# A change to a kernel

A Trainium2 kernel in raw Bass. Each change is traced through the code before it is run; then its result is given, and at the end why.

## The reference

~~~python
import numpy as np
import jax
import jax.numpy as jnp
def _softmax(x, axis=-1):
    return jax.nn.softmax(x, axis=axis)
def _gelu(x):
    return jax.nn.gelu(x, approximate=True)
def _silu(x):
    return jax.nn.silu(x)
def _sigmoid(x):
    return jax.nn.sigmoid(x)
def _layernorm(x, axis=-1, eps=1e-05):
    m = jnp.mean(x, axis=axis, keepdims=True)
    v = jnp.var(x, axis=axis, keepdims=True)
    return (x - m) / jnp.sqrt(v + eps)
def _scatter_add(tgt, idx, src, axis=0):
    return tgt.at[idx].add(src)
def _segment_sum(src, seg, n):
    return jax.ops.segment_sum(src, seg, n)
kernel_name = 'mk_adj_ffn_d1_adj_r2_10da6a'
def setup_inputs(seed: int=0):
    np.random.seed(seed)
    _w = jnp.asarray
    def _rec_inputs():
        import jax
        import jax.numpy as jnp
        _gk = jax.random.key(seed)
        x = -0.0002928 + 1 * jax.random.normal(jax.random.fold_in(_gk, 1), (128, 64, 128), jnp.float32)
        _a = jax.random.bernoulli(jax.random.fold_in(_gk, 2), 0.125, (64, 64))
        _a = jnp.logical_or(_a, jnp.swapaxes(_a, -1, -2))
        _a = jnp.logical_or(_a, jnp.eye(64, dtype=bool))
        adj = _a.astype(jnp.int32)
        return (x, adj)
    x, adj = _rec_inputs()
    def _L0_gnn_setup():
        import jax, jax.numpy as jnp
        import numpy as np
        ALPHA = 0.2
        key = jax.random.key(seed)
        k1, k2, k3, k4 = jax.random.split(key, 4)
        B, N, Din, Dout = (8, 1024, 128, 128)
        h = jax.random.normal(k1, (B, N, Din), dtype=jnp.float32)
        adj = jax.random.randint(k2, (N, N), 0, 2, dtype=jnp.int32)
        w_bound = float(np.sqrt(6.0 / (Din + Dout)))
        a_bound = float(np.sqrt(6.0 / (2 * Dout + 1)))
        W = jax.random.uniform(k3, (Din, Dout), dtype=jnp.float32, minval=-w_bound, maxval=w_bound)
        a = jax.random.uniform(k4, (2 * Dout, 1), dtype=jnp.float32, minval=-a_bound, maxval=a_bound)
        return {'h': h, 'adj': adj, 'W': W, 'a': a}
    _L0_gnn_all = _L0_gnn_setup()
    _L0_gnn_in = {k: v for k, v in _L0_gnn_all.items() if k in ('W', 'a')}
    del _L0_gnn_all
    def _L0_ffn_setup():
        import jax, jax.numpy as jnp
        import numpy as np
        B, S, D, H, E, K = (8, 4096, 128, 512, 8, 2)
        key = jax.random.key(seed)
        ks = jax.random.split(key, 7)
        s_in = 1.0 / np.sqrt(D)
        s_hid = 1.0 / np.sqrt(H)
        return {'x': jax.random.normal(ks[0], (B, S, D), dtype=jnp.float32), 'Wg': jax.random.uniform(ks[1], (E, D), jnp.float32, -s_in, s_in), 'bg': jax.random.uniform(ks[2], (E,), jnp.float32, -s_in, s_in), 'W1': jax.random.uniform(ks[3], (E, H, D), jnp.float32, -s_in, s_in), 'b1': jax.random.uniform(ks[4], (E, H), jnp.float32, -s_in, s_in), 'W2': jax.random.uniform(ks[5], (E, D, H), jnp.float32, -s_hid, s_hid), 'b2': jax.random.uniform(ks[6], (E, D), jnp.float32, -s_hid, s_hid)}
    _L0_ffn_all = _L0_ffn_setup()
    _L0_ffn_in = {k: v for k, v in _L0_ffn_all.items() if k in ('Wg', 'bg', 'W1', 'b1', 'W2', 'b2')}
    del _L0_ffn_all
    return {'x': x, 'adj': adj, 'L0_gnn_W': _L0_gnn_in['W'], 'L0_gnn_a': _L0_gnn_in['a'], 'L0_ffn_Wg': _L0_ffn_in['Wg'], 'L0_ffn_bg': _L0_ffn_in['bg'], 'L0_ffn_W1': _L0_ffn_in['W1'], 'L0_ffn_b1': _L0_ffn_in['b1'], 'L0_ffn_W2': _L0_ffn_in['W2'], 'L0_ffn_b2': _L0_ffn_in['b2']}
def reference(x, adj, L0_gnn_W, L0_gnn_a, L0_ffn_Wg, L0_ffn_bg, L0_ffn_W1, L0_ffn_b1, L0_ffn_W2, L0_ffn_b2):
    import jax
    import jax.numpy as jnp
    def _L0_gnn_ref(h, adj, W, a):
        import jax, jax.numpy as jnp
        import numpy as np
        ALPHA = 0.2
        Wh = jnp.matmul(h, W)
        D = W.shape[1]
        e_src = jnp.matmul(Wh, a[:D])
        e_dst = jnp.matmul(Wh, a[D:])
        e = e_src + jnp.swapaxes(e_dst, 1, 2)
        e = jnp.where(e > 0, e, ALPHA * e)
        mask = (adj > 0)[None, :, :]
        e = jnp.where(mask, e, -jnp.inf)
        alpha_w = jax.nn.softmax(e, axis=-1)
        h_prime = jnp.matmul(alpha_w, Wh)
        return jax.nn.elu(h_prime)
    def _L0_ffn_ref(x, Wg, bg, W1, b1, W2, b2):
        import jax, jax.numpy as jnp
        import numpy as np
        B, S, D, H, E, K = (8, 4096, 128, 512, 8, 2)
        gate_scores = jnp.einsum('bsd,ed->bse', x, Wg) + bg
        topk_scores, topk_idx = jax.lax.top_k(gate_scores, K)
        topk_probs = jax.nn.softmax(topk_scores, axis=-1)
        combine = jnp.sum(topk_probs[..., None] * jax.nn.one_hot(topk_idx, E, dtype=x.dtype), axis=-2)
        out = jnp.zeros_like(x)
        for e in range(E):
            h = jax.nn.relu(jnp.einsum('bsd,hd->bsh', x, W1[e]) + b1[e])
            y = jnp.einsum('bsh,dh->bsd', h, W2[e]) + b2[e]
            out = out + combine[..., e:e + 1] * y
        return out
    x = x + _L0_gnn_ref(_layernorm(x, axis=-1), adj, L0_gnn_W, L0_gnn_a)
    x = x + _L0_ffn_ref(_layernorm(x, axis=-1), L0_ffn_Wg, L0_ffn_bg, L0_ffn_W1, L0_ffn_b1, L0_ffn_W2, L0_ffn_b2)
    return x
_drawn_inputs = setup_inputs
def setup_inputs(seed=0):
    import zlib
    import numpy as np
    out = dict(_drawn_inputs(seed))
    spreads = {}
    factors = {'L0_ffn_b1': 4.006, 'L0_ffn_b2': 3.186}
    for name, (base, spread) in spreads.items():
        noise = np.random.default_rng([zlib.crc32(name.encode()), seed]).standard_normal(out[name].shape)
        drawn = base * np.exp(spread * noise) if base else spread * noise
        out[name] = jnp.asarray(drawn.astype(out[name].dtype))
    for name, factor in factors.items():
        out[name] = (out[name] * factor).astype(out[name].dtype)
    return out
~~~

## The kernel

This version passes the check below. Parts that the changes do not touch are left out, as marked.

~~~python
import concourse.bass as bass
from concourse import mybir
from contextlib import ExitStack
F32 = mybir.dt.float32
F32R = mybir.dt.float32r
BF16 = mybir.dt.bfloat16
I32 = mybir.dt.int32
U32 = mybir.dt.uint32
ALU = mybir.AluOpType
ACT = mybir.ActivationFunctionType
AX = mybir.AxisListType.X
P = 128
NODES = 64
TOKENS = 128 * NODES
D = 128
H = 512
E = 8
SUB = 4
GROUP = SUB * P
GROUPS = TOKENS // GROUP
HC = H // P
WEIGHT, ID = D, D + 1
ROW = D + 2
CAP = TOKENS + GROUP
EPS = 1e-5
SLOPE = 0.2
AHEAD = 4
BATCHES = [slice(0, 1), slice(1, AHEAD)]
BATCH = AHEAD - 1
FULL = TOKENS // GROUP
BUFS = 4
QUADS = 7
POOL_SUMS = 4
FILL_STEP, FILL_NORM, FILL_TABLE = 3, 8, 45
EARLY_SUMS = 6
STAGES = 5
MASKED = -1e30
META = 4
FIRST = 1
HIGH, LOW = 9, 10
C_IDENT = 0
C_BEFORE = C_IDENT + P
C_EXPERT = C_BEFORE + P
C_BASE = C_EXPERT + 2 * SUB * E
C_TOKEN = C_BASE + SUB * E
C_PAD = C_TOKEN + 2 * SUB
C_FULL = C_PAD + SUB
C_END = C_FULL + FULL
def shape_constants(np):
    c = np.zeros((P, C_END), np.float32)
    c[:, C_IDENT:C_IDENT + P] = np.eye(P)
    c[:, C_BEFORE:C_BEFORE + P] = np.triu(np.ones((P, P)), 1)
    c[:, C_EXPERT:C_BASE] = np.tile(np.arange(E), 2 * SUB)
    c[:, C_BASE:C_TOKEN] = np.tile(np.arange(E) * CAP, SUB)
    for k in range(2):
        c[:, C_TOKEN + k * SUB:C_TOKEN + (k + 1) * SUB] = (np.arange(P)[:, None] * SUB + np.arange(SUB)[None, :]
                                                           + k * TOKENS - GROUP)
    c[:, C_PAD:C_FULL] = 2 * TOKENS + np.arange(P)[:, None] * SUB + np.arange(SUB)[None, :]
    c[:, C_FULL:C_END] = GROUP * (np.arange(FULL) + 1)
    return c
def gnn_moe_kernel(nc, x, adj, w, wt, a, wg_t, bg, w1_t, b1_t, w2_t, b2_t, consts, out):
    ctx = ExitStack()
    with ctx:
        def sb(name, shape, dt=F32):
            return ctx.enter_context(nc.sbuf_tensor(name, shape, dt))
        def sem(name):
            return ctx.enter_context(nc.semaphore(name))
        slots = nc.dram_tensor("expert_slots", [E * CAP, ROW], F32, kind="Internal").ap()
        moe_rows = nc.dram_tensor("moe_rows", [2 * TOKENS + GROUP, D], F32, kind="Internal").ap()
        moe_groups = moe_rows[0:2 * TOKENS, :].rearrange("(k g p s) d -> k g p (s d)", k=2, s=SUB, p=P)
        x_groups = x.rearrange("(g s p) d -> g p s d", s=SUB, p=P)
        out_groups = out.rearrange("(g s p) d -> g p s d", s=SUB, p=P)
        cst = sb("cst", [P, C_END])
        ident = cst[:, C_IDENT:C_IDENT + P]
        expert_no = cst[:, C_EXPERT:C_BASE].rearrange("p (k s e) -> p k s e", k=2, s=SUB)
        ident_b = sb("ident_b", [P, P], BF16)
        before_b = sb("before_b", [P, P], BF16)
        ones_b = sb("ones_b", [P, P], BF16)
        log_v = sb("log_v", [P, BATCH, SUB])
        root = sb("root", [P, BATCH, SUB])
# ... lines 81 to 100 left out
        pad_rows = sb("pad_rows", [P, SUB, ROW])
# ... lines 102 to 145 left out
        slot_p = sb("slot_p", [P, 2, SUB, E])
        slot_i = [sb(f"slot_i{q}", [P, 2 * SUB], I32) for q in range(2)]
        token_f = sb("token_f", [P, 2, SUB])
        count_f = sb("count_f", [P, GROUPS + 1, E])
        count_i = sb("count_i", [P, E], I32)
        blocks_f = sb("blocks_f", [P, E])
        blocks_i = sb("blocks_i", [P, E], I32)
        blocks_r = sb("blocks_r", [P, E])
        blocks_m = sb("blocks_m", [P, E])
        ones8 = sb("ones8", [P, E])
        until_f = sb("until_f", [P, E])
        until_i = sb("until_i", [P, E + 2], I32)
        late_f = sb("late_f", [P, GROUPS // 2 - 1])
        late_i = sb("late_i", [P, GROUPS // 2 - 1], I32)
        pairs_f = sb("pairs_f", [P, 1])
        short = sb("short", [P, FULL, 2, GROUPS // 2])
        due_f = sb("due_f", [P, FULL, 2])
        due_i = sb("due_i", [P, FULL, 2], I32)
        xs = sb("xs", [P, SUB, ROW])
        xh = sb("xh", [P, GROUP], F32R)
        xl = sb("xl", [P, GROUP], F32R)
        meta = sb("meta", [P, META, SUB, 2])
        hr = [v[:, :, :].rearrange("p s d -> p (s d)") for v in (z, score, prob, prob_t)]
        hh = sb("hh", [P, HC, GROUP], F32R)
        hl = sb("hl", [P, HC, GROUP], F32R)
        yb = sb("yb", [P, GROUP])
        ys = [hrelu, hexp, u, xn1]
        ysi = [sb(f"ysi{b}", [P, SUB], I32) for b in range(BUFS)]
        def moe_in(k, g):
            free = E if k == 0 else E - 1
            home = ((w1_raw, w2_raw), (w1_hi, w1_lo, w2_hi))[k][g // free][:, g % free]
            return home.bitcast(F32) if len(home.shape) == 2 else home.bitcast(F32).rearrange("p c d -> p (c d)")
        bank = [ctx.enter_context(nc.psum_tensor(f"bank{n}", [P, 512], F32)) for n in range(8)]
# ... lines 179 to 260 left out
        slotp_ok = sem("slotp_ok")
        token_ok = sem("token_ok")
        slot_ok = sem("slot_ok")
        base_ok = sem("base_ok")
        count_ok = sem("count_ok")
        blocks_ok = sem("blocks_ok")
        late_ok = sem("late_ok")
        landed = sem("landed")
        pool_sum_ok = sem("pool_sum_ok")
        table_ok = sem("table_ok")
        pads_out = sem("pads_out")
        pad0_out = sem("pad0_out")
        xs_in = sem("xs_in")
        xs_ps = sem("xs_ps")
        xh_ok = sem("xh_ok")
        xl_ok = sem("xl_ok")
        meta_ok = sem("meta_ok")
        h_ps = sem("h_ps")
        r_ok = sem("r_ok")
        hh_even_ok = sem("hh_even_ok")
        hh_odd_ok = sem("hh_odd_ok")
        hl_ok = sem("hl_ok")
        y_ps = sem("y_ps")
        yb_ok = sem("yb_ok")
        yt_ps = sem("yt_ps")
# ... lines 286 to 290 left out
        due_met = sem("due_met")
        moe_got, moe_got1 = ([sem(f"{n}{g}") for g in range(GROUPS)] for n in ("moe_got", "moe_got1_"))
        x_in, rows_out = ([sem(f"{n}{q}") for q in range(2)] for n in ("x_in", "rows_out"))
        scattered = [sem(f"scattered{b}") for b in range(BUFS)]
        def tiles(ap):
            return ap[:, :].rearrange("p (t j) -> p t j", t=SUB)
        def later(n):
            return not isinstance(n, int) or n > 0
        def norms(gx):
            return 2 if not isinstance(gx, int) or gx + AHEAD < GROUPS else 1
        def by_steps(eng, step):
            def at(t):
                step(t, [t - n if 0 <= t - n < GROUPS else None for n in range(STAGES)], t % 2, t // 2)
            for t in range(LOW):
                at(t)
            with eng.Fori(LOW // 2, GROUPS // 2 - 1) as m:
                for q in range(2):
                    step(2 * m + q, [2 * m + (q - n) for n in range(STAGES)], q, m)
            for t in range(GROUPS - 2, GROUPS + STAGES - 1):
                at(t)
        def block_bound(eng, e):
            return eng.value_load(until_i[0:1, e:e + 1], min_val=1, max_val=TOKENS * 2 // GROUP + E)
        def block_bounds(eng):
            eng.wait_ge(table_ok, 1)
            return [0] + [block_bound(eng, e) for e in range(E)]
        def pairs_and_rest(eng):
            eng.wait_ge(table_ok, 1)
            return [eng.value_load(until_i[0:1, E + n:E + n + 1], min_val=1, max_val=most) for n, most in ((0, E), (1, 2))]
        def all_sent(eng, pairs, rest):
            for b in range(2):
                eng.wait_ge(scattered[b], pairs * (16 * SUB) + 16 * SUB * QUADS)
            eng.wait_ge(scattered[2], rest * (16 * SUB) + 16 * SUB * QUADS)
            eng.wait_ge(scattered[3], 16 * SUB * (QUADS + 1))
        block = ctx.enter_context(nc.Block())
        @block.sync
        def _(sp):
            sp.dma_start(a_sb[:, :], a).then_inc(c_a, 16)
            sp.dma_start(cst[:, :], consts).then_inc(c_cst, 16)
            sp.dma_start(x_all[:, 0, :, :], x_groups[0]).then_inc(x_in[0], 16)
            sp.dma_start(wt_sb[:, :], wt).then_inc(c_wt, 16)
            sp.wait_ge(int_zeros, 1)
            sp.dma_start(adj_i[0:NODES, 0:NODES], adj).then_inc(c_adj0, 16)
            sp.dma_start(adj_i[NODES:P, NODES:P], adj).then_inc(c_adj1, 16)
            sp.dma_start(w_sb[:, :], w).then_inc(c_w, 16)
            sp.dma_start(x_all[:, 1, :, :], x_groups[1]).then_inc(x_in[1], 16)
            sp.dma_start(wg_sb[:, :], wg_t).then_inc(c_wg, 16)
            sp.dma_start(bg_sb[:, :], bg.partition_broadcast(P)).then_inc(c_bg, 16)
            with sp.Fori(1, GROUPS // 2) as m:
                for q in range(2):
                    sp.wait_ge(x_in[q], 16 * m)
                    sp.dma_start(x_all[:, bass.ds(2 * m + q, 1), :, :],
                                 x_groups[bass.ds(2 * m + q, 1)].rearrange("g p s d -> p g s d")).then_inc(x_in[q], 16)
            sp.dma_start(w1_raw[:, :, :], w1_t).then_inc(c_w1, 16)
            sp.dma_start(w2_raw[:, :, :, :], w2_t).then_inc(c_w2, 16)
            sp.dma_start(b1_sb[:, :, :], b1_t).then_inc(c_b1, 16)
            sp.dma_start(b2_sb[:, :], b2_t).then_inc(c_b2, 16)
            def pass_on(m, q):
                g = 2 * m + q
                xn2_due, sent, passed = [v if isinstance(v, int) else nc.snap(v) for v in
                                         (SUB * g + SUB, 16 * 2 * SUB * m, 32 * g)]
                sp.wait_ge(xn2_ok, xn2_due)
                if later(m):
                    sp.wait_ge(rows_out[q], sent)
                if later(g):
                    sp.wait_ge(rowx_ok, passed)
                for k in range(2):
                    sp.dma_start(rows[q][:, k, :, 0:D], xn2[q][:, :, :]).then_inc(rowx_ok, 16)
            for q in range(2):
                pass_on(0, q)
            with sp.Fori(1, GROUPS // 2) as m:
                for q in range(2):
                    pass_on(m, q)
            sp.wait_ge(pads_ok, 1)
            sp.wait_ge(table_ok, 1)
            n = sp.value_load(count_i[0:1, 0:1], min_val=0, max_val=TOKENS)
            sp.dma_start(slots[bass.ds(n, GROUP), :].rearrange("(p s) r -> p s r", s=SUB), pad_rows[:, :, :]).then_inc(pad0_out, 16)
            def load_block(first_row, i):
                sp.wait_ge(xs_ps, i + FIRST)
                sp.wait_ge(meta_ok, i + FIRST)
                sp.dma_start(xs[:, :, :], slots[bass.ds(first_row, GROUP), :].rearrange("(p s) r -> p s r", s=SUB)
                             ).then_inc(xs_in, 16)
            bounds = [0, block_bound(sp, 0)]
            with sp.Fori(0, bounds[1]) as i:
                own = nc.s_assert_within(i, 0, FULL - 1, skip_runtime_bounds_check_because="an expert has at most TOKENS tokens")
                for q in range(2):
                    due = sp.value_load(due_i[0:1, bass.ds(own, 1), q], min_val=16 * 2 * SUB, max_val=16 * 2 * SUB * (GROUPS // 2))
                    sp.wait_ge(rows_out[q], due)
                    sp.sem_inc(due_met, 1)
                sp.wait_ge(pad0_out, 16)
                load_block(own * GROUP, i)
            for q in range(2):
                sp.wait_ge(rows_out[q], 16 * 2 * SUB * (GROUPS // 2))
            for e in range(1, E):
                bounds.append(block_bound(sp, e))
                sp.wait_ge(pads_out, 16 * e)
                with sp.Fori(bounds[e], bounds[e + 1]) as i:
                    row = nc.s_assert_within((i - bounds[e]) * GROUP + e * CAP, e * CAP, (e + 1) * CAP - GROUP,
                                             skip_runtime_bounds_check_because="an expert has at most TOKENS tokens")
                    load_block(row, i)
            sp.wait_ge(xs_in, bounds[E] * 16)
            sp.sem_inc(xs_in, 16)
            def read_plane(k, g):
                sp.dma_start(moe_in(k, g), moe_groups[k, g]).then_inc((moe_got, moe_got1)[k][g], 16)
            sp.wait_ge(landed, bounds[E - 1])
            sp.sem_inc(due_met, 1)
            for g in range(GROUPS):
                read_plane(0, g)
            sp.wait_ge(late_ok, 4)
            for h in range(GROUPS // 2):
                due = bounds[E]
                if h < GROUPS // 2 - 1:
                    due = sp.value_load(late_i[0:1, h:h + 1], min_val=E - 1, max_val=TOKENS * 2 // GROUP + E)
                sp.wait_ge(landed, due)
                sp.sem_inc(due_met, 1)
                for g in (2 * h, 2 * h + 1):
                    read_plane(1, g)
        @block.gpsimd
        def _(pool):
            nc.gpsimd.memset(adj_i[:, :], 0).then_inc(int_zeros, 1)
            nc.gpsimd.memset(pad_rows[:, :, :], 0.0).then_inc(row_zeros, 1)
            pool.wait_ge(c_cst, 16)
            pool.wait_ge(row_zeros, 1)
            nc.gpsimd.tensor_copy(pad_rows[:, :, ID].bitcast(I32), cst[:, C_PAD:C_FULL]).then_inc(pads_ok, 1)
            def step(t, groups, q, m):
                gr = groups[4]
                if gr is not None:
                    pool.wait_ge(slot_ok, gr + 1)
                    pool.wait_ge(rowx_ok, 32 * (gr + 1))
                    pool.sem_inc(stood, 1)
                    for k in range(2):
                        for j in range(SUB):
                            nc.gpsimd.indirect_dma_start(
                                out=slots, out_offset=bass.IndirectOffsetOnAxis(
                                    ap=slot_i[q][:, k * SUB + j:k * SUB + j + 1], axis=0),
                                in_=rows[q][:, k, j, :], in_offset=None).then_inc(rows_out[q], 16)
            by_steps(pool, step)
            pairs, rest = pairs_and_rest(pool)
            def send_rows(i, b):
                pool.wait_ge(ys_ok, i + (FIRST + 2))
                pool.sem_inc(stood, 1)
                for t in range(SUB):
                    nc.gpsimd.indirect_dma_start(
                        out=moe_rows, out_offset=bass.IndirectOffsetOnAxis(ap=ysi[b][:, t:t + 1], axis=0),
                        in_=ys[b][:, t, :], in_offset=None).then_inc(scattered[b], 16)
            def land(b, sent):
                pool.wait_ge(scattered[b], sent * (16 * SUB))
                pool.sem_inc(landed, 1)
            def pool_sum(g):
                pool.wait_ge(moe_got[g], 16)
                x2 = x_all[:, g, :, :].rearrange("p s d -> p (s d)")
                nc.gpsimd.tensor_tensor(x2, x2, moe_in(0, g), ALU.add).then_inc(pool_sum_ok, 1)
            with pool.Fori(0, QUADS) as m:
                for b in range(BUFS):
                    send_rows(BUFS * m + b, b)
            for b in range(BUFS):
                pool.wait_ge(scattered[b], QUADS * (16 * SUB))
            pool.sem_inc(landed, BUFS * QUADS)
            with pool.Fori(0, pairs) as n:
                for b in range(2):
                    send_rows(2 * n + (BUFS * QUADS + b), b)
                for b in range(2):
                    land(b, n + (QUADS + 1))
            with pool.Fori(0, rest) as r:
                send_rows(2 * pairs + r + BUFS * QUADS, 2)
                land(2, r + (QUADS + 1))
            send_rows(2 * pairs + rest + BUFS * QUADS, 3)
            pool_sum(GROUPS - POOL_SUMS)
            land(3, QUADS + 1)
            for g in range(GROUPS - POOL_SUMS + 1, GROUPS):
                pool_sum(g)
        @block.scalar
        def _(act):
            nc.scalar.preload_act_table_set("natural_log_exp_and_others")
            act.wait_ge(c_cst, 16)
            nc.scalar.copy(act_scratch[:, :], cst[:, 0:1]).then_inc(yb_ok, FIRST)
            def high_halves(e):
                act.wait_ge(c_w1, 16)
                act.wait_ge(c_w2, 16)
                nc.scalar.copy(w1_hi[:, bass.ds(e, 1), :].rearrange("p e h -> p (e h)"),
                               w1_raw[:, bass.ds(e, 1), :].rearrange("p e h -> p (e h)"))
                nc.scalar.copy(w2_hi[:, bass.ds(e, 1), :, :].rearrange("p e c d -> p (e c d)"),
                               w2_raw[:, bass.ds(e, 1), :, :].rearrange("p e c d -> p (e c d)")).then_inc(hi_ok, 1)
            act.wait_ge(wa_ps, 1)
            nc.scalar.copy(w_a[:, :, :], ps_setup[:, 0:2 * P].rearrange("p (k j) -> p k j", k=2)).then_inc(wa_ok, 1)
            def first_root(b):
                n = BATCHES[b].stop - BATCHES[b].start
                act.wait_ge(var1_ok, b + 1)
                if b > 0:
                    act.wait_ge(rstd1_ok, b)
                nc.scalar.activation(log_v[:, 0:n, :], var1[:, BATCHES[b], :], ACT.Ln).then_inc(log1_ok, 1)
                act.wait_ge(log1_ok, b + 1)
                nc.scalar.activation(root[:, 0:n, :], log_v[:, 0:n, :], ACT.Exp, scale=-0.5).then_inc(root1_ok, 1)
            def step(t, groups, q, m):
# ... lines 484 to 532 left out
                if gx is not None:
# ... lines 534 to 536 left out
                    for j in range(SUB):
                        nc.scalar.activation(xn2[q][:, j, :], x_all[:, bass.ds(gx, 1), j, :].rearrange("p g d -> p (g d)"), ACT.Identity, bias=shift[:, j:j + 1],
                                             scale=rstds[:, bass.ds(gx, 1), 0, j]).then_inc(xn2_ok, 1)
                if g0 is not None:
                    act.wait_ge(wh_ps, g0 + 1)
# ... lines 542 to 554 left out
            def round_x(i):
                act.wait_ge(xs_ps, i + FIRST + 1)
                nc.scalar.copy(xh[:, :], ps_x[:, :]).then_inc(xh_ok, 1)
            round_x(0)
            bounds = [0]
            for e in range(E):
                bounds.append(block_bound(act, e))
                if e + 1 < E:
                    n = act.value_load(count_i[0:1, e + 1:e + 2], min_val=0, max_val=TOKENS)
                    act.dma_start(slots[bass.ds(n + (e + 1) * CAP, GROUP), :].rearrange("(p s) r -> p s r", s=SUB),
                                  pad_rows[:, :, :]).then_inc(pads_out, 16)
                with act.Fori(bounds[e], bounds[e + 1]) as i:
                    for c in range(HC):
                        act.wait_ge(h_ps, HC * i + (c + 1))
                        nc.scalar.activation(hr[c], ps_h[c][:, :], ACT.Relu, bias=b1_sb[:, e, c:c + 1]
                                             ).then_inc(r_ok, 1)
                        if c % 2:
                            nc.scalar.activation(hh[:, c, :], ps_h[c][:, :], ACT.Relu, bias=b1_sb[:, e, c:c + 1]
                                                 ).then_inc(hh_odd_ok, 1)
                    round_x(i + 1)
                    act.wait_ge(y_ps, i + 1)
                    nc.scalar.activation(yb[:, :], ps_y[:, :], ACT.Identity, bias=b2_sb[:, e:e + 1]
                                         ).then_inc(yb_ok, 1)
            for g in range(GROUPS):
                act.wait_ge(final_ok, g + 1)
                act.dma_start(out_groups[g], x_all[:, g, :, :]).then_inc(out_ok, 16)
            act.wait_ge(out_ok, 16 * GROUPS)
        @block.vector
        def _(dve):
            nc.vector.memset(ones_b[:, :], 1.0)
            nc.vector.memset(ones8[:, :], 1.0).then_inc(meta_ok, FIRST)
            nc.vector.memset(yb[:, :], 0.0).then_inc(ys_ok, FIRST + 1)
            nc.vector.memset(meta[:, :, :, :], 0.0)
            nc.vector.memset(count_f[:, 0, :], 0.0).then_inc(start_ok, 1)
            dve.wait_ge(c_cst, 16)
            nc.vector.tensor_copy(ident_b[:, :], ident)
# ... lines 591 to 604 left out
            def first_stats(b):
# ... lines 606 to 615 left out
                dve.wait_ge(aggr1_ok, b + 1)
                nc.vector.tensor_scalar(var1[:, BATCHES[b], :], mv1[:, BATCHES[b], :, 1], EPS, None, ALU.add).then_inc(var1_ok, 1)
            def first_rstd(b):
                n = BATCHES[b].stop - BATCHES[b].start
                dve.wait_ge(root1_ok, b + 1)
                nc.vector.tensor_tensor(square[:, 0:n, :], root[:, 0:n, :], root[:, 0:n, :], ALU.mult).then_inc(square1_ok, 1)
                dve.wait_ge(square1_ok, 2 * b + 1)
                nc.vector.scalar_tensor_tensor(square[:, 0:n, :], square[:, 0:n, :], -0.5, var1[:, BATCHES[b], :], ALU.mult, ALU.mult
                                               ).then_inc(square1_ok, 1)
                dve.wait_ge(square1_ok, 2 * b + 2)
                nc.vector.scalar_tensor_tensor(rstd1[:, BATCHES[b], :], square[:, 0:n, :], 1.5, root[:, 0:n, :], ALU.add, ALU.mult
                                               ).then_inc(rstd1_ok, 1)
            def step(t, groups, q, m):
# ... lines 629 to 631 left out
                if gr is not None:
                    dve.wait_ge(rank_ps, gr + 1)
                    dve.wait_ge(base_ok, gr + 1)
                    nc.vector.tensor_tensor(rank[:, :, :], ps_rank.rearrange("p (t e) -> p t e", t=SUB),
                                            base[:, :, :], ALU.add).then_inc(rank_ok, 1)
                    nc.vector.tensor_tensor(count_f[:, bass.ds(gr + 1, 1), :].rearrange("p g e -> p (g e)"), ps_count,
                                            count_f[:, bass.ds(gr, 1), :].rearrange("p g e -> p (g e)"), ALU.add
# ... lines 639 to 648 left out
                if gr is not None:
# ... lines 650 to 652 left out
                    with nc.allow_low_precision(reason="one term of a sum is a slot's number, the others are zero"):
                        nc.vector.tensor_reduce(slot_i[q][:, :], slot_p[:, :, :, :].rearrange("p k t e -> p (k t) e"),
                                                AX, ALU.add).then_inc(slot_ok, 1)
                if gx is not None and norms(gx) > 1:
                    dve.wait_ge(x_in[q], 16 * (m + 2))
# ... lines 658 to 671 left out
                if gx is not None:
                    dve.wait_ge(u_ok, gx + 1)
                    nc.vector.scalar_tensor_tensor(x_all[:, bass.ds(gx, 1), :, :].rearrange("p g s d -> p (g s) d"),
                                                   u[:, :, :], -1.0,
                                                   x_all[:, bass.ds(gx, 1), :, :].rearrange("p g s d -> p (g s) d"),
                                                   ALU.add, ALU.add).then_inc(x2_ok, 1)
                if gx is not None:
                    dve.wait_ge(x2_ok, gx + 1)
# ... lines 680 to 704 left out
                if gl is not None:
                    if later(gl):
                        dve.wait_ge(rowid_ok, gl)
                        dve.wait_ge(token_ok, gl)
                    nc.vector.tensor_scalar(token_f[:, :, :], token_f[:, :, :], float(GROUP), None, ALU.add).then_inc(token_ok, 1)
                if gx is not None:
                    for j in range(SUB):
# ... lines 712 to 761 left out
                if gx is not None:
                    dve.wait_ge(root2_ok, gx + 1)
                    n = norms(gx)
                    nc.vector.tensor_tensor(square2[:, 0:n, :], root2[:, 0:n, :], root2[:, 0:n, :], ALU.mult).then_inc(square2_ok, 1)
                if gl is not None:
                    dve.wait_ge(gape_ok, gl + 1)
                    nc.vector.tensor_scalar(gap_1[:, :], gap_e[:, :], 1.0, None, ALU.add).then_inc(gap1_ok, 1)
                if gx is not None:
                    dve.wait_ge(square2_ok, 2 * gx + 1)
# ... lines 771 to 777 left out
                if gx is not None:
# ... lines 779 to 781 left out
                    nc.vector.scalar_tensor_tensor(rstds[:, bass.ds(gx, 1), 0:n, :].rearrange("p g k s -> p (g k) s"), square2[:, 0:n, :],
                                                   1.5, root2[:, 0:n, :], ALU.add, ALU.mult).then_inc(rstd2_ok, 1)
                if gl is not None:
                    dve.wait_ge(p1_ok, gl + 1)
# ... lines 786 to 792 left out
                if gl is not None:
# ... lines 794 to 797 left out
                    nc.vector.scalar_tensor_tensor(rows[1 - q][:, 1, :, ID].bitcast(I32), above[:, :], -float(TOKENS), token_f[:, 1, :],
                                                   ALU.mult, ALU.add).then_inc(rowid_ok, 1)
                if isinstance(t, int) and t + 1 < len(BATCHES):
                    first_stats(t + 1)
# ... lines 802 to 805 left out
            def low_halves(e):
                dve.wait_ge(hi_ok, e + 1)
                for lo, raw, hi in ((w1_lo[:, bass.ds(e, 1), :], w1_raw[:, bass.ds(e, 1), :], w1_hi[:, bass.ds(e, 1), :]),
                                    (w2_lo[:, bass.ds(e, 1), :, :], w2_raw[:, bass.ds(e, 1), :, :],
                                     w2_hi[:, bass.ds(e, 1), :, :])):
                    flat = "p e h -> p (e h)" if raw is not None and len(raw.shape) == 3 else "p e c d -> p (e c d)"
                    last = nc.vector.tensor_tensor(lo.rearrange(flat), raw.rearrange(flat), hi.rearrange(flat).bitcast(F32),
                                                   ALU.subtract)
                last.then_inc(lo_ok, 1)
# ... lines 815 to 819 left out
            dve.wait_ge(blocks_ok, 1)
            nc.vector.tensor_scalar(blocks_i[:, :], blocks_f[:, :], 0.5 - 0.5 / GROUP, None, ALU.subtract).then_inc(blocks_ok, 1)
            dve.wait_ge(blocks_ok, 2)
            nc.vector.tensor_copy(blocks_r[:, :], blocks_i[:, :]).then_inc(blocks_ok, 1)
            dve.wait_ge(blocks_ok, 3)
            nc.vector.tensor_scalar(blocks_m[:, :], blocks_r[:, :], 1.0, None, ALU.max).then_inc(blocks_ok, 1)
            dve.wait_ge(blocks_ok, 4)
            nc.vector.tensor_tensor_scan(until_f[:, :], ones8[:, :], blocks_m[:, :], 0.0, ALU.mult, ALU.add).then_inc(blocks_ok, 1)
            dve.wait_ge(blocks_ok, 5)
            nc.vector.tensor_copy(until_i[:, 0:E], until_f[:, :])
# ... lines 830 to 833 left out
            nc.vector.tensor_tensor(short[:, :, :, :], cst[:, C_FULL:C_END][:, :, None, None].to_broadcast([P, FULL, 2, GROUPS // 2]),
                                    count_f[:, 0:GROUPS, 0].rearrange("p (m q) -> p q m", q=2)[:, None, :, :]
                                    .to_broadcast([P, FULL, 2, GROUPS // 2]), ALU.is_gt).then_inc(blocks_ok, 1)
            dve.wait_ge(blocks_ok, 7)
            nc.vector.scalar_tensor_tensor(blocks_f[:, 0:1], pairs_f[:, :], -2.0, until_f[:, E - 1:E], ALU.mult, ALU.add
                                           ).then_inc(blocks_ok, 1)
            dve.wait_ge(blocks_ok, 8)
            nc.vector.tensor_reduce(due_f[:, :, :], short[:, :, :, :], AX, ALU.add).then_inc(blocks_ok, 1)
            dve.wait_ge(blocks_ok, 9)
            nc.vector.tensor_scalar(until_i[:, E + 1:E + 2], blocks_f[:, 0:1], float(BUFS * QUADS + 1), None, ALU.subtract)
# ... lines 844 to 847 left out
            def low_x(i):
                dve.wait_ge(xh_ok, i + 1)
                nc.vector.tensor_tensor(xl[:, :], ps_x[:, :], xh[:, :].bitcast(F32), ALU.subtract).then_inc(xl_ok, 1)
            def keep_meta(i):
                dve.wait_ge(xs_in, 16 * (i + 1))
                nc.vector.tensor_copy(meta[:, bass.ds(i & (META - 1), 1), :, :].rearrange("p n t k -> p (n t) k"),
                                      xs[:, :, WEIGHT:ROW]).then_inc(meta_ok, 1)
            def weigh(i, b, sent):
                kept = (i + META) & (META - 1)
                dve.wait_ge(meta_ok, i + FIRST + 1)
                dve.wait_ge(yt_ps, i + 2)
                if later(sent):
                    dve.wait_ge(scattered[b], sent * (16 * SUB))
                nc.vector.tensor_tensor(ys[b][:, :, :], tiles(ps_yt), meta[:, bass.ds(kept, 1), :, 0].rearrange("p n t -> p (n t)")
                                        [:, :, None].to_broadcast([P, SUB, D]), ALU.mult)
                nc.vector.tensor_copy(ysi[b][:, :], meta[:, bass.ds(kept, 1), :, 1].rearrange("p n t -> p (n t)").bitcast(I32)
                                      ).then_inc(ys_ok, 1)
            def halve_hidden(i):
                dve.wait_ge(ys_ok, i + FIRST)
                for c in range(HC):
                    if c % 2 == 0:
                        dve.wait_ge(r_ok, HC * i + (c + 1))
                        nc.vector.tensor_copy(hh[:, c, :], hr[c]).then_inc(hh_even_ok, 1)
                    if c == 0:
                        keep_meta(i + 1)
                    if c % 2 == 0:
                        dve.wait_ge(hh_even_ok, HC // 2 * i + (c // 2 + 1))
                    else:
                        dve.wait_ge(hh_odd_ok, HC // 2 * i + (c // 2 + 1))
                    nc.vector.tensor_tensor(hl[:, c, :], hr[c], hh[:, c, :].bitcast(F32), ALU.subtract
                                            ).then_inc(hl_ok, 1)
                low_x(i + 1)
            def turn(i, b, sent):
                halve_hidden(i + 1)
                weigh(i, b, sent)
            nc.vector.tensor_scalar(late_f[:, :], count_f[:, 2:GROUPS:2, E - 1], float(GROUP - 1), 1.0 / GROUP, ALU.add, ALU.mult
                                    ).then_inc(late_ok, 1)
            dve.wait_ge(late_ok, 1)
            nc.vector.tensor_scalar(late_i[:, :], late_f[:, :], 0.5 - 0.5 / GROUP, None, ALU.subtract).then_inc(late_ok, 1)
            dve.wait_ge(late_ok, 2)
            nc.vector.tensor_copy(late_f[:, :], late_i[:, :]).then_inc(late_ok, 1)
            dve.wait_ge(late_ok, 3)
            nc.vector.tensor_tensor(late_i[:, :], late_f[:, :], until_f[:, E - 2:E - 1].to_broadcast([P, GROUPS // 2 - 1]), ALU.add
                                    ).then_inc(late_ok, 1)
            keep_meta(0)
            low_x(0)
            halve_hidden(0)
            for b in range(BUFS):
                turn(b, b, 0)
            with dve.Fori(1, QUADS) as m:
                for b in range(BUFS):
                    turn(BUFS * m + b, b, m)
            with dve.Fori(0, pairs) as n:
                for b in range(2):
                    turn(2 * n + (BUFS * QUADS + b), b, n + QUADS)
            with dve.Fori(0, rest) as r:
                turn(2 * pairs + r + BUFS * QUADS, 2, r + QUADS)
            def low_sum(g):
                dve.wait_ge(moe_got[g], 16)
                x2 = x_all[:, g, :, :].rearrange("p s d -> p (s d)")
                nc.vector.tensor_tensor(x2, x2, moe_in(0, g), ALU.add).then_inc(sum_ok, 1)
            for g in range(EARLY_SUMS):
                low_sum(g)
# ... lines 911 to 913 left out
            for g in range(GROUPS):
# ... lines 915 to 919 left out
                x2 = x_all[:, g, :, :].rearrange("p s d -> p (s d)")
                nc.vector.tensor_tensor(x2, x2, moe_in(1, g), ALU.add).then_inc(final_ok, 1)
        @block.tensor
        def _(pe):
            pe.wait_ge(c_cst, 16)
            pe.wait_ge(c_wt, 16)
            pe.wait_ge(a_rep_ok, 1)
            nc.tensor.matmul(ps_setup[:, 0:P], wt_sb[:, :], a_rep[:, 0, :], start=True, stop=True).then_inc(xs_ps, FIRST)
            nc.tensor.matmul(ps_setup[:, P:2 * P], wt_sb[:, :], a_rep[:, 1, :], start=True, stop=True).then_inc(wa_ps, 1)
            def fill(tile, n):
                for _ in range(n):
                    nc.tensor.matmul(tiles(tile), ident_b[:, :], mask_b[:, :, :], start=True, stop=True)
# ... lines 932 to 1012 left out
            def transpose_x(i):
                pe.wait_ge(xs_in, 16 * (i + 1))
                for t in range(SUB):
                    last = nc.tensor.transpose(ps_x[:, t * P:(t + 1) * P], xs[:, t, 0:D], ident)
                last.then_inc(xs_ps, 1)
            def transpose_y(i):
                pe.wait_ge(yb_ok, i + (FIRST + 1))
                pe.wait_ge(ys_ok, i + (1 + FIRST))
                for t in range(SUB):
                    last = nc.tensor.transpose(ps_yt[:, t * D:(t + 1) * D], yb[:, t * P:(t + 1) * P], ident)
                last.then_inc(yt_ps, 1)
# ... lines 1024 to 1049 left out
def kernel(x, adj, L0_gnn_W, L0_gnn_a, L0_ffn_Wg, L0_ffn_bg, L0_ffn_W1, L0_ffn_b1, L0_ffn_W2, L0_ffn_b2):
# ... lines 1051 to 1053 left out
    def laid(v):
        return np.ascontiguousarray(v)
# ... lines 1056 to 1071 left out
    aps = {n: nc.dram_tensor(n, v.shape, mybir.dt.from_np(v.dtype), kind="ExternalInput").ap() for n, v in arrays.items()}
    out = nc.dram_tensor("out", (TOKENS, D), F32, kind="ExternalOutput").ap()
# ... lines 1074 to 1077 left out
~~~

## The check

Each version is built for the chip and then run in the instruction-level simulator with its race detector on. The run must end, and the outputs must be finite and agree with the reference within bounds. A version can fail by a data race, a semaphore race, a deadlock, NaN or inf, wrong values, a read of memory that it has not written, or a refusal by the build. The simulator fills memory that was never written with NaN and refuses most reads of bytes that still belong to an earlier tile.

## Change 1, to the kernel above

~~~diff
--- before.py
+++ after.py
@@ -36,6 +36,7 @@
 STAGES = 5
 MASKED = -1e30
 META = 4
+LEAD = 2
 FIRST = 1
 HIGH, LOW = 9, 10
 C_IDENT = 0
@@ -65,7 +66,7 @@
             return ctx.enter_context(nc.sbuf_tensor(name, shape, dt))
         def sem(name):
             return ctx.enter_context(nc.semaphore(name))
-        slots = nc.dram_tensor("expert_slots", [E * CAP, ROW], F32, kind="Internal").ap()
+        slots = nc.dram_tensor("expert_slots", [E * CAP + LEAD * GROUP, ROW], F32, kind="Internal").ap()
         moe_rows = nc.dram_tensor("moe_rows", [2 * TOKENS + GROUP, D], F32, kind="Internal").ap()
         moe_groups = moe_rows[0:2 * TOKENS, :].rearrange("(k g p s) d -> k g p (s d)", k=2, s=SUB, p=P)
         x_groups = x.rearrange("(g s p) d -> g p s d", s=SUB, p=P)
@@ -155,8 +156,8 @@
         ones8 = sb("ones8", [P, E])
         until_f = sb("until_f", [P, E])
         until_i = sb("until_i", [P, E + 2], I32)
-        late_f = sb("late_f", [P, GROUPS // 2 - 1])
-        late_i = sb("late_i", [P, GROUPS // 2 - 1], I32)
+        late_f = sb("late_f", [P, GROUPS // 2 - 1, 2])
+        late_i = sb("late_i", [P, GROUPS // 2 - 1, 2], I32)
         pairs_f = sb("pairs_f", [P, 1])
         short = sb("short", [P, FULL, 2, GROUPS // 2])
         due_f = sb("due_f", [P, FULL, 2])
@@ -270,6 +271,7 @@
         table_ok = sem("table_ok")
         pads_out = sem("pads_out")
         pad0_out = sem("pad0_out")
+        beyond_out = sem("beyond_out")
         xs_in = sem("xs_in")
         xs_ps = sem("xs_ps")
         xh_ok = sem("xh_ok")
@@ -321,6 +323,11 @@
                 eng.wait_ge(scattered[b], pairs * (16 * SUB) + 16 * SUB * QUADS)
             eng.wait_ge(scattered[2], rest * (16 * SUB) + 16 * SUB * QUADS)
             eng.wait_ge(scattered[3], 16 * SUB * (QUADS + 1))
+        def load_block(eng, first_row, i):
+            eng.wait_ge(xs_ps, i + FIRST)
+            eng.wait_ge(meta_ok, i + FIRST)
+            eng.dma_start(xs[:, :, :], slots[bass.ds(first_row, GROUP), :].rearrange("(p s) r -> p s r", s=SUB)
+                          ).then_inc(xs_in, 16)
         block = ctx.enter_context(nc.Block())
         @block.sync
         def _(sp):
@@ -364,11 +371,6 @@
             sp.wait_ge(table_ok, 1)
             n = sp.value_load(count_i[0:1, 0:1], min_val=0, max_val=TOKENS)
             sp.dma_start(slots[bass.ds(n, GROUP), :].rearrange("(p s) r -> p s r", s=SUB), pad_rows[:, :, :]).then_inc(pad0_out, 16)
-            def load_block(first_row, i):
-                sp.wait_ge(xs_ps, i + FIRST)
-                sp.wait_ge(meta_ok, i + FIRST)
-                sp.dma_start(xs[:, :, :], slots[bass.ds(first_row, GROUP), :].rearrange("(p s) r -> p s r", s=SUB)
-                             ).then_inc(xs_in, 16)
             bounds = [0, block_bound(sp, 0)]
             with sp.Fori(0, bounds[1]) as i:
                 own = nc.s_assert_within(i, 0, FULL - 1, skip_runtime_bounds_check_because="an expert has at most TOKENS tokens")
@@ -377,33 +379,36 @@
                     sp.wait_ge(rows_out[q], due)
                     sp.sem_inc(due_met, 1)
                 sp.wait_ge(pad0_out, 16)
-                load_block(own * GROUP, i)
+                load_block(sp, own * GROUP, i)
             for q in range(2):
                 sp.wait_ge(rows_out[q], 16 * 2 * SUB * (GROUPS // 2))
-            for e in range(1, E):
+            n = sp.value_load(count_i[0:1, E - 1:E], min_val=0, max_val=TOKENS)
+            for k in range(LEAD):
+                sp.dma_start(slots[bass.ds(n + ((E - 1) * CAP + (k + 1) * GROUP), GROUP), :].rearrange("(p s) r -> p s r", s=SUB),
+                             pad_rows[:, :, :]).then_inc(beyond_out, 16)
+            for e in range(1, E - 1):
                 bounds.append(block_bound(sp, e))
                 sp.wait_ge(pads_out, 16 * e)
                 with sp.Fori(bounds[e], bounds[e + 1]) as i:
                     row = nc.s_assert_within((i - bounds[e]) * GROUP + e * CAP, e * CAP, (e + 1) * CAP - GROUP,
                                              skip_runtime_bounds_check_because="an expert has at most TOKENS tokens")
-                    load_block(row, i)
-            sp.wait_ge(xs_in, bounds[E] * 16)
-            sp.sem_inc(xs_in, 16)
+                    load_block(sp, row, i)
+            bounds.append(block_bound(sp, E - 1))
+            sp.wait_ge(pads_out, 16 * (E - 1))
+            for n in range(LEAD):
+                load_block(sp, (E - 1) * CAP + n * GROUP, bounds[E - 1] + n)
             def read_plane(k, g):
                 sp.dma_start(moe_in(k, g), moe_groups[k, g]).then_inc((moe_got, moe_got1)[k][g], 16)
-            sp.wait_ge(landed, bounds[E - 1])
-            sp.sem_inc(due_met, 1)
-            for g in range(GROUPS):
-                read_plane(0, g)
             sp.wait_ge(late_ok, 4)
-            for h in range(GROUPS // 2):
-                due = bounds[E]
-                if h < GROUPS // 2 - 1:
-                    due = sp.value_load(late_i[0:1, h:h + 1], min_val=E - 1, max_val=TOKENS * 2 // GROUP + E)
-                sp.wait_ge(landed, due)
-                sp.sem_inc(due_met, 1)
-                for g in (2 * h, 2 * h + 1):
-                    read_plane(1, g)
+            for k in range(2):
+                for h in range(GROUPS // 2):
+                    due = bounds[E - 1 + k]
+                    if h < GROUPS // 2 - 1:
+                        due = sp.value_load(late_i[0:1, h:h + 1, k], min_val=1, max_val=TOKENS * 2 // GROUP + E)
+                    sp.wait_ge(landed, due)
+                    sp.sem_inc(due_met, 1)
+                    for g in (2 * h, 2 * h + 1):
+                        read_plane(k, g)
         @block.gpsimd
         def _(pool):
             nc.gpsimd.memset(adj_i[:, :], 0).then_inc(int_zeros, 1)
@@ -425,16 +430,17 @@
                                 in_=rows[q][:, k, j, :], in_offset=None).then_inc(rows_out[q], 16)
             by_steps(pool, step)
             pairs, rest = pairs_and_rest(pool)
-            def send_rows(i, b):
+            def send_rows(i, b, landings=()):
                 pool.wait_ge(ys_ok, i + (FIRST + 2))
                 pool.sem_inc(stood, 1)
                 for t in range(SUB):
+                    if t == SUB // 2 and landings:
+                        for of, sent in landings:
+                            pool.wait_ge(scattered[of], sent * (16 * SUB))
+                        pool.sem_inc(landed, 1)
                     nc.gpsimd.indirect_dma_start(
                         out=moe_rows, out_offset=bass.IndirectOffsetOnAxis(ap=ysi[b][:, t:t + 1], axis=0),
                         in_=ys[b][:, t, :], in_offset=None).then_inc(scattered[b], 16)
-            def land(b, sent):
-                pool.wait_ge(scattered[b], sent * (16 * SUB))
-                pool.sem_inc(landed, 1)
             def pool_sum(g):
                 pool.wait_ge(moe_got[g], 16)
                 x2 = x_all[:, g, :, :].rearrange("p s d -> p (s d)")
@@ -442,20 +448,18 @@
             with pool.Fori(0, QUADS) as m:
                 for b in range(BUFS):
                     send_rows(BUFS * m + b, b)
-            for b in range(BUFS):
+            for b in range(BUFS - 1):
                 pool.wait_ge(scattered[b], QUADS * (16 * SUB))
-            pool.sem_inc(landed, BUFS * QUADS)
+            pool.sem_inc(landed, BUFS * QUADS - 1)
             with pool.Fori(0, pairs) as n:
-                for b in range(2):
-                    send_rows(2 * n + (BUFS * QUADS + b), b)
-                for b in range(2):
-                    land(b, n + (QUADS + 1))
+                send_rows(2 * n + BUFS * QUADS, 0, ((3, QUADS), (1, n + QUADS)))
+                send_rows(2 * n + (BUFS * QUADS + 1), 1, ((0, n + (QUADS + 1)),))
             with pool.Fori(0, rest) as r:
-                send_rows(2 * pairs + r + BUFS * QUADS, 2)
-                land(2, r + (QUADS + 1))
-            send_rows(2 * pairs + rest + BUFS * QUADS, 3)
+                send_rows(2 * pairs + r + BUFS * QUADS, 2, ((1, pairs + QUADS), (2, r + QUADS)))
+            send_rows(2 * pairs + rest + BUFS * QUADS, 3, ((2, rest + QUADS),))
             pool_sum(GROUPS - POOL_SUMS)
-            land(3, QUADS + 1)
+            pool.wait_ge(scattered[3], (QUADS + 1) * (16 * SUB))
+            pool.sem_inc(landed, 1)
             for g in range(GROUPS - POOL_SUMS + 1, GROUPS):
                 pool_sum(g)
         @block.scalar
@@ -572,6 +576,12 @@
                             nc.scalar.activation(hh[:, c, :], ps_h[c][:, :], ACT.Relu, bias=b1_sb[:, e, c:c + 1]
                                                  ).then_inc(hh_odd_ok, 1)
                     round_x(i + 1)
+                    if e == E - 1:
+                        act.wait_ge(beyond_out, 16 * LEAD)
+                        row = nc.s_assert_within((i - bounds[e]) * GROUP + (e * CAP + LEAD * GROUP), e * CAP + LEAD * GROUP,
+                                                 (e + 1) * CAP + (LEAD - 1) * GROUP,
+                                                 skip_runtime_bounds_check_because="an expert has at most TOKENS tokens")
+                        load_block(act, row, i + LEAD)
                     act.wait_ge(y_ps, i + 1)
                     nc.scalar.activation(yb[:, :], ps_y[:, :], ACT.Identity, bias=b2_sb[:, e:e + 1]
                                          ).then_inc(yb_ok, 1)
@@ -880,14 +890,14 @@
             def turn(i, b, sent):
                 halve_hidden(i + 1)
                 weigh(i, b, sent)
-            nc.vector.tensor_scalar(late_f[:, :], count_f[:, 2:GROUPS:2, E - 1], float(GROUP - 1), 1.0 / GROUP, ALU.add, ALU.mult
+            nc.vector.tensor_scalar(late_f[:, :, :], count_f[:, 2:GROUPS:2, E - 2:E], float(GROUP - 1), 1.0 / GROUP, ALU.add, ALU.mult
                                     ).then_inc(late_ok, 1)
             dve.wait_ge(late_ok, 1)
-            nc.vector.tensor_scalar(late_i[:, :], late_f[:, :], 0.5 - 0.5 / GROUP, None, ALU.subtract).then_inc(late_ok, 1)
+            nc.vector.tensor_scalar(late_i[:, :, :], late_f[:, :, :], 0.5 - 0.5 / GROUP, None, ALU.subtract).then_inc(late_ok, 1)
             dve.wait_ge(late_ok, 2)
-            nc.vector.tensor_copy(late_f[:, :], late_i[:, :]).then_inc(late_ok, 1)
+            nc.vector.tensor_copy(late_f[:, :, :], late_i[:, :, :]).then_inc(late_ok, 1)
             dve.wait_ge(late_ok, 3)
-            nc.vector.tensor_tensor(late_i[:, :], late_f[:, :], until_f[:, E - 2:E - 1].to_broadcast([P, GROUPS // 2 - 1]), ALU.add
+            nc.vector.tensor_tensor(late_i[:, :, :], late_f[:, :, :], until_f[:, None, E - 3:E - 1].to_broadcast([P, GROUPS // 2 - 1, 2]), ALU.add
                                     ).then_inc(late_ok, 1)
             keep_meta(0)
             low_x(0)
~~~

### Trace

1. The hunks in order.
- `LEAD = 2`; `slots` grows by 2 × 512 rows.
- `late_f` and `late_i` become [128, 7, 2].
- New semaphore `beyond_out`.
- `load_block` now takes an engine.
- SP writes two more pad groups for expert 7, loops only over experts 1 to 6, issues the first two blocks of expert 7, and drops `sp.sem_inc(xs_in, 16)`.
- Plane 0 is read by pairs of groups, as plane 1 was.
- Pool: `land` goes, and `send_rows` takes `landings` in its middle; the bulk increment of `landed` is 27 instead of 28.
- ACT issues block `i + LEAD` inside expert 7's loop.
- DVE computes `late_*` for experts 6 and 7.

2. SP's bounds. `bounds = [0, u0]`; `range(1, 7)` appends u1 to u6; `bounds.append(block_bound(sp, E - 1))` appends u7. So `bounds[7]` = u6, the blocks of experts 0 to 6, and `bounds[8]` = u7 = T. Both names used by `bounds[E - 1 + k]` exist.

3. Who loads each block? Let B = `bounds[7]`. SP loads B and B+1. ACT at i = B loads B+2, at a middle i loads i+2, and at i = T-1 loads T+1. If expert 7 has one block (T = B+1), SP loads B and B+1 = T, and ACT loads T+1. Every index appears once. Block T replaces the removed `sem_inc`: `keep_meta(i + 1)` and `low_x(i + 1)` reach T, and `xs_in` reaches 16(T+1) by a real DMA.

4. Can ACT wait for itself? The load at i waits `xs_ps >= i+3`; `round_x(i + 1)` just before it waits for the same number. It also waits `meta_ok >= i+3`, which is `keep_meta(i + 1)` in `halve_hidden(i)`. That needs `xs_in >= 16(i+2)`, `r_ok >= 4i+1` (given by ACT earlier in this trip) and the weighs up to i-2, whose `yb` ACT wrote in earlier trips. Nothing later on ACT is needed. At i = B, block B+1 comes from SP, whose load waits only for the transpose and meta of block B. At i = T-1, `keep_meta(T)` belongs to the halving of T-1, which is in turn T-2; the printed turns cover 28 + 2·pairs + rest = T-1 blocks, 0 to T-2. No cycle.

5. Can two loads overlap in `xs` or mix on `xs_in`? Load n is issued after n transposes and n `keep_meta` calls, each of which waited for `xs_in` of block n-1. So all 16 increments of load n-1 precede load n, whichever queue issues it. The Trainium skill's DMA page warns about two DMAs in flight sharing one semaphore; here only one is in flight. The same waits order the readers of `xs` before the overwrite.

6. Load T+1 has no consumer and no waiter on its last increment. Its write to `xs` comes after the last transpose and meta read, and no printed later line touches `xs`. It is wasted, but orders nothing wrongly.

7. Is what blocks T and T+1 read written? Let n be expert 7's tokens. ACT pads [n, n+512); SP pads [n+512, n+1024) and [n+1024, n+1536). With c = max(1, ceil(n/512)) blocks, the reads end at 512(c+2). For n = 0 that is 1536, exactly covered; for n = 513 it is 2048 against 2049; for n = 1024 it is 2048 against 2560. The largest pad end is 7·CAP + 8192 + 1536 = 8·CAP + 1024, the new size. ACT's largest asserted start plus 512 is also 8·CAP + 1024. In bounds and finite.

8. Does ACT's read of `slots` have an order behind its writers? `act.wait_ge(beyond_out, 16 * LEAD)` waits for the total of both DMAs, so neither can stand in for the other. SP issues them after both full `rows_out` waits, so the scatters are ordered too. Expert 7's ordinary pad was waited for by `sp.wait_ge(pads_out, 16 * (E - 1))` before SP's two loads, and ACT waits for the transpose of B+1. The beyond pads read `pad_rows` after `pads_ok`, and do not overlap ACT's pad or the token rows.

9. Does `landed` overstate after the first loop? Pool waits for 7 sends each on `scattered[0]`, `[1]`, `[2]` and adds 27, claiming blocks 0 to 26. Blocks 3, 7, ..., 23 use `scattered[3]`, which is not waited for here. However, Pool sent block 27 only after `ys_ok >= 30`, which `weigh(27, 3, 6)` gives after waiting `scattered[3] >= 384`. Those six landed. Block 27 is correctly excluded.

10. Pairs, n = 0: the send of block 28 waits `scattered[3] >= 448` and makes `landed` 28 (block 27). The send of 29 waits `scattered[0] >= 512` and makes 29 (block 28). A middle trip n: block 28+2n waits `scattered[1] >= 64(n+7)`, all earlier sends on 1, for block 27+2n. At the end, `landed` = 27 + 2·pairs.

11. Rest, r = 0: `(1, pairs + QUADS)` proves block 27 + 2·pairs. For r = 1 the wait is `scattered[2] >= 512` after two scatters of the current block have been issued on that same semaphore. Can their 32 increments fill the count? `turn(..., 2, r + QUADS)` made DVE wait for 512 before `ys_ok`, and `send_rows` waited for that `ys_ok` before its first scatter. The 512 was already complete, so the new ones cannot be what meets it. The last send waits `scattered[2] >= 64(rest + 7)` for block T-2, giving T-1; the final wait of 512 on 3 gives T.

12. Does anyone starve? `pool_sum(12)` needs plane 0 of group 12. SP's plane 0 waits are at most `bounds[7]` ≤ T-1, since expert 7 has at least one block, and `landed` is T-1 by then. SP is no longer needed for loads after B+1.

13. The thresholds. `count_f[:, 2:GROUPS:2, E - 2:E]` is [128, 7, 2], columns for experts 6 and 7; `until_f[:, None, E - 3:E - 1]` gives u5 and u6. So k = 0 is u5 + ceil(count6/512), and k = 1 is the old formula. Index h uses `count_f` at 2h+2, the tokens before group 2h+2, which is what groups 2h and 2h+1 need. The old plane 0 wait at u6 means expert 7 never writes plane 0, so expert 6 is its last writer. Slots come in group order through `base` and `count_f`. Minimum 1 holds, as u5 ≥ 6. The broadcast and integer output are ordinary three-dimensional DVE operands, and each stage waits on `late_ok`.

14. Do the plane reads overwrite live weights? Plane 0 goes to the raw weights, read by the halvings; DVE's printed FFN comes after `low_halves` is defined, but its calls are in left-out lines. Any `landed` value is at least 27, late in the FFN, whose matmuls need the halves. Plane 1 goes to slices 0 to 6 of `w1_hi` and `w1_lo` and to slices 0 and 1 of `w2_hi`, and every due is at least u6, so the last block of expert 6 has passed PE, `yt_ps`, `weigh` and its scatter. Expert 7's slice is index 7 and stays untouched. Removing SP's wait on `xs_in` therefore loses no needed order.

15. Weighing. The riskiest new access is ACT's load of `xs` from expert 7's slots, closed by `eng.wait_ge(xs_ps, i + FIRST)`, `eng.wait_ge(meta_ok, i + FIRST)` and `act.wait_ge(beyond_out, 16 * LEAD)`. Next is the `scattered[2]` wait in mid-send, closed by DVE's earlier wait. What remains is the unawaited last load and the left-out tails of DVE and PE. No fault was found; the forecast is a pass.

Verdict before the run: it passes the check (chance of passing: 84 in 100).

### Result

The version passed the check. It also gave the right result on a Trainium2 chip.

## Why change 1 passed

A near version produced NaN or inf:

~~~text
NonfiniteError: expert_slots has 37440 nan elements, 56.25%
~~~

From that version to this one:

~~~diff
--- before.py
+++ after.py
@@ -272,4 +272,5 @@
         pads_out = sem("pads_out")
         pad0_out = sem("pad0_out")
+        beyond_out = sem("beyond_out")
         xs_in = sem("xs_in")
         xs_ps = sem("xs_ps")
@@ -382,4 +383,8 @@
             for q in range(2):
                 sp.wait_ge(rows_out[q], 16 * 2 * SUB * (GROUPS // 2))
+            n = sp.value_load(count_i[0:1, E - 1:E], min_val=0, max_val=TOKENS)
+            for k in range(LEAD):
+                sp.dma_start(slots[bass.ds(n + ((E - 1) * CAP + (k + 1) * GROUP), GROUP), :].rearrange("(p s) r -> p s r", s=SUB),
+                             pad_rows[:, :, :]).then_inc(beyond_out, 16)
             for e in range(1, E - 1):
                 bounds.append(block_bound(sp, e))
@@ -573,4 +578,5 @@
                     round_x(i + 1)
                     if e == E - 1:
+                        act.wait_ge(beyond_out, 16 * LEAD)
                         row = nc.s_assert_within((i - bounds[e]) * GROUP + (e * CAP + LEAD * GROUP), e * CAP + LEAD * GROUP,
                                                  (e + 1) * CAP + (LEAD - 1) * GROUP,
~~~

Expert 7's loads now run ahead. When expert 7 has two or more blocks, `load_block(act, row, i + LEAD)` also fetches blocks T and T+1, past the tokens; when it has one block, SP fetches T and ACT fetches T+1. With n tokens and c = max(1, ceil(n/512)) blocks, the reads reach row 512(c+2). ACT's ordinary pad covers only n to n+512. The two added SP stores write `pad_rows` over the next 1024 rows, so the written span ends at n+1536, never short of the reads. `act.wait_ge(beyond_out, 16 * LEAD)` makes ACT wait for both stores in full.

The near version lacks the stores, their semaphore and the wait. Its message fits one load of 512 × 130 = 66560 elements: 37440 is 56.25%, or 288 whole rows. That is the gap 512c - n for block T, so likely n leaves 224 over a multiple of 512; block T+1 would have been wholly unwritten. The checker objected to the read itself, although those rows feed no weighed block.

The deciding rule is the checker's: unwritten memory is NaN. Ordering two DMAs by the full completion count comes from the Trainium skill's page on DMA bandwidth and descriptors. Stores present but the wait absent: not run.

The trace in hindsight. The forecast was right. Step 7 decided it, by comparing the read end 512(c+2) with the pad end n+1536, and step 8 added the wait that orders them. The recount agrees, and the near message shows the gap that step 7 excludes. Step 7's "In bounds and finite" counts rows and not order, and step 8 covers only ACT's loads. If expert 7 has one block and n is below 512, SP itself loads block T, whose rows from n+512 to 1024 come from the first beyond store. The likely n of the near message would give that case only if n were 224, and the printed run does not show how many blocks expert 7 has. The other steps hold. Step 6 rightly called load T+1 unused, but its "no printed later line" leaves the unprinted tails open. Step 14 rested on left-out calls for when the raw weights are last read. The pass settles those doubts for the simulator, and the correct chip run agrees for its inputs. Steps 9 to 11 on `landed` hold by the code.

To carry over. When loads are issued a fixed number of blocks ahead, compute the last row that the surplus loads read for an empty, a partial and a full last block, and check that stores cover it and that the loading engine waits for their full count, or for that of a later DMA of the same queue on all 16 SDMA engines, itself or through another engine's wait and signal.
